# A change to a kernel

A Trainium2 kernel in raw Bass. Each change is traced through the code before it is run; then its result is given, and at the end why.

## The inputs

From the reference program:

~~~python
kernel_name = 'mk_adj_preln_d4_adj_256_df95b5'
~~~

The reference program's inputs, by name, type and shape:

~~~text
x: float32 [16, 1024, 256]
adj: int32 [16, 1024, 1024]
L0_gnn_Wq: float32 [256, 256]
L0_gnn_bq: float32 [256]
L0_gnn_Wk: float32 [256, 256]
L0_gnn_bk: float32 [256]
L0_gnn_Wv: float32 [256, 256]
L0_gnn_bv: float32 [256]
L0_gnn_Wo: float32 [256, 256]
L0_gnn_bo: float32 [256]
L1_gnn_W_msg: float32 [256, 256]
L1_gnn_W_upd: float32 [256, 256]
L1_gnn_bias: float32 [256]
L2_gnn_W: float32 [256, 256]
L2_gnn_a1: float32 [32]
L2_gnn_a2: float32 [32]
L2_gnn_edge_emb: float32 [50, 8]
L2_gnn_ln_gamma: float32 [256]
L2_gnn_ln_beta: float32 [256]
L3_gnn_W: float32 [256, 256]
L3_gnn_a: float32 [512, 1]
~~~

## The kernel

This version passes the check below. Parts that the changes do not touch are left out, as marked.

~~~python
from contextlib import ExitStack
import numpy as np
import concourse.bass as bass
from concourse import mybir
class Steps:
    def __init__(self, engine, semaphore):
        self.engine, self.semaphore, self.count = engine, semaphore, 0
    def did(self, instruction):
        instruction.then_inc(self.semaphore, 1)
        self.count += 1
        return self.count
    def after(self, count):
        self.engine.wait_ge(self.semaphore, count)
def build_program(nc, x_dram, adj_dram, w, out_dram):
    f32, f16, bf16, i32 = mybir.dt.float32, mybir.dt.float16, mybir.dt.bfloat16, mybir.dt.int32
    ALU, ACT, AX = mybir.AluOpType, mybir.ActivationFunctionType, mybir.AxisListType
    B, N, D = x_dram.shape
    P = 128
    NT = N // P
    DT = D // P
    H = 8
    HD = D // H
    HG = 4
    NG = H // HG
    NH = N // 512
# ... lines 26 to 31 left out
    STEP = 2.0 ** 60
# ... lines 33 to 35 left out
    EARLY = 4
# ... lines 37 to 39 left out
    SINGLES = 2
    PAIRS = (NT - SINGLES) // 2
    OPS = SINGLES + PAIRS
    ctx = ExitStack()
    with ctx:
        def sb(name, shape, dt):
            return ctx.enter_context(nc.sbuf_tensor(name, shape, dt))
# ... lines 47 to 49 left out
        hT = sb("hT", [P, DT, N], f32)
        adjN = sb("adjN", [P, NT, N], f16)
        adjT = sb("adjT", [P, NT, N], f16)
        maskN = sb("maskN", [P, NT, N], bf16)
        headpairs = sb("headpairs", [P, 8192], f32)
# ... lines 55 to 57 left out
        zbuf = sb("zbuf", [P, 3, N], f32)
        pbuf = sb("pbuf", [P, 3, N], f32)
        pairs16 = headpairs[:, :].bitcast(f16)
        QP = pairs16[:, 0:H * N].rearrange("p (h n) -> p h n", h=H)
        KP = pairs16[:, H * N:2 * H * N].rearrange("p (h n) -> p h n", h=H)
        MHW = 258
# ... lines 64 to 70 stand in the diff
        chosen = wide[:, :].bitcast(f16).rearrange("p (b t n) -> p b t n", b=2, t=NT)
        step = zbuf[:, :, :].bitcast(bf16).rearrange("p b (q n) -> p b q n", q=2)
        s1_rows = qkparts[0:2 * H, 0:N]
        bigV, smallV = x_next, V
        partH, partL = (m[:, :, :].bitcast(f16).rearrange("p t n -> p (t n)")[:, 0:NT * H * 2 * HW]
# ... lines 76 to 85 left out
        bv_b, bo_b, b1_b, gam_b, bet_b = (sb(n, [P, D], f32) for n in
                                          ("bv_b", "bo_b", "b1_b", "gam_b", "bet_b"))
        bq_c, bk_c = sb("bq_c", [P, DT], f32), sb("bk_c", [P, DT], f32)
        a2_b = sb("a2_b", [P, 2, HD], f32)
        edge_b = sb("edge_b", [P, H], f32)
        both = sb("both", [P, H], f32)
# ... lines 92 to 103 stand in the diff
        bcS = sb("bcS", [P, 2, P], f32)
        deg = sb("deg", [P, NT, 2], f32)
        gmax = sb("gmax", [P, 2 + NH], f32)
# ... lines 107 to 119 left out
        bank = [pair[i // 2][:, (i % 2) * 512:(i % 2) * 512 + 512] for i in range(8)]
# ... lines 121 to 123 left out
        with nc.Block() as block:
            @block.sync
            def _(sp):
                for name, dst in (("L0_gnn_Wq", wq), ("L0_gnn_Wk", wk), ("L0_gnn_Wv", wv),
                                  ("L0_gnn_Wo", wo), ("L1_gnn_W_msg", wmsg), ("L1_gnn_W_upd", wupd),
                                  ("L2_gnn_W", w2), ("L3_gnn_W", w3)):
                    sp.dma_start(dst[:, :, :], w[name].rearrange("(t p) n -> p t n", p=P)).then_inc(w_in, 16)
                sp.wait_ge(w_in, 8 * 16)
            @block.scalar
            def _(act):
# ... lines 134 to 149 left out
            def _(pool):
                nc.gpsimd.memset(nhalf[:, :], -0.5)
                nc.gpsimd.memset(two_c[:, :], 2.0)
                nc.gpsimd.memset(identF[:, :], 0.0).then_inc(ident_set, 1)
                nc.gpsimd.memset(identH[:, :], 0.0).then_inc(ident_set, 1)
# ... lines 155 to 160 left out
            def _(dve):
# ... lines 162 to 164 left out
                nc.vector.tensor_scalar(bq_c[:, :], bq_c[:, :], QSCALE, None, ALU.mult)
                nc.vector.tensor_scalar(bet_b[:, :], bet_b[:, :], -2.0, None, ALU.add)
                nc.vector.tensor_scalar(wq[:, :, :].rearrange("p t d -> p (t d)"),
# ... lines 168 to 173 stand in the diff
                            pbuf[:, c, k * D:(k + 1) * D].rearrange("p (h d) -> p h d", h=H),
                            w2[:, c, :].rearrange("p (h d) -> p h d", h=H),
                            a2_b[:, k, :].unsqueeze(1).to_broadcast([P, H, HD]), ALU.mult))
                        n = steps.did(nc.vector.tensor_tensor(
                            pbuf[:, c, (2 + k) * D:(3 + k) * D],
                            w3[:, c, :], zbuf[:, 0, k * D:(k + 1) * D], ALU.mult))
                steps.after(n)
                for c in range(DT):
                    for k in range(2):
                        nc.vector.tensor_reduce(wa2[:, c, k, :],
                                                pbuf[:, c, k * D:(k + 1) * D].rearrange("p (h d) -> p h d", h=H),
                                                AX.X, ALU.add)
# ... lines 186 to 192 stand in the diff
                 "msg_psum", "msg_hi", "msg_parts", "ones_set", "agg_psum", "upd_psum",
                 "s_rows", "s_cols", "wh_psum", "gmax_ready", "gmax_spread", "theta_ready", "t2_ready", "s1_row", "s1_out",
                 "exp_ready", "lifted", "small_ready", "big_ready", "small_hi", "big_hi", "den_hi", "den_lo",
                 "small_lo", "big_lo",
                 "share_psum", "share_copied", "step_ready", "m_ready", "m_used", "head_psum", "head_read",
                 "hout_ready", "shift0_ready", "shift3_ready", "shift4_ready", "z4_ready", "gamma_done", "y_ready", "y_exp",
                 "a3_psum", "f3_cols", "wh3_psum", "f3_ready", "a3_ready", "e3_ready", "b3_ready",
                 "wh3_copied", "flat_ready", "max_ready", "pu_ready", "g3_ready", "out3_psum", "o_exp",
                 "x_done0", "x_done1", "x_done2", "x_done3", "dve_steps", "out_written"]
        names += [f"adj_in{t}" for t in range(NT)] + [f"{of}_pairs{h}" for of in ("query", "key") for h in range(H)]
        names += [f"s1_in{h}" for h in range(H)]
        for L in range(5):
# ... lines 205 to 211 stand in the diff
            "pv_done": GROUPS, "rden_ready": GROUPS, "sums_spread": GROUPS, "sums_copied": GROUPS, "ctx_ready": GROUPS,
            "projected": NT, "x_done0": NT, "x_done1": NT, "x_done2": NT // 2, "x_done3": NT // 2,
            "masked": NT, "biased": 1, "adjT_psum": NT, "adjT_ready": NT,
            "msg_psum": NT // 2, "msg_hi": NT // 2, "msg_parts": NT // 2, "ones_set": 1, "agg_psum": NT, "upd_psum": NT,
            "s_rows": NH, "s_cols": 1, "wh_psum": NT // 2, "gmax_ready": 1, "gmax_spread": 1, "theta_ready": 1,
            "t2_ready": 1, "s1_row": NH, "exp_ready": 3, "lifted": 1, "small_ready": NT // 2, "big_ready": NT // 2,
# ... lines 218 to 228 left out
        for L in range(5):
            PER_BATCH.update({f"ln_var{L}": NT // 2, f"ln_rstd{L}": NT // 2, f"ln_x{L}": NT, f"ln_psum{L}": NT // 2,
                              f"hT_ready{L}": NT // 2})
        def at(name, b, count):
            return b * PER_BATCH[name] + count
        def unit(u):
# ... lines 235 to 254 stand in the diff
            for t in (2 * k, 2 * k + 1):
                n = steps.did(nc.vector.bn_aggr(meanvar[:, t, :], stats[:, t, :]))
            steps.after(n)
            nc.vector.tensor_scalar(vareps[:, 2 * k:2 * k + 2], meanvar[:, 2 * k:2 * k + 2, 1], EPS, None, ALU.add)\
                .then_inc(S[f"ln_var{L}"], 1)
        def norm_apply(dve, b, L, k, nodes):
            dve.wait_ge(S[f"ln_rstd{L}"], at(f"ln_rstd{L}", b, k + 1))
            for t in (2 * k, 2 * k + 1):
# ... lines 263 to 278 stand in the diff
        def norm_roots(pool, b, L):
            for k in range(NT // 2):
                norm_root(pool, b, L, k)
        def ln_pair(pe, b, L, k, to):
            for t in (2 * k, 2 * k + 1):
# ... lines 284 to 327 stand in the diff
            stack(sp, QP, (QH, QH, QL, QL), 0, S["query_pairs0"])
            sp.wait_ge(S["k_parts"], at("k_parts", b, NH))
            stack(sp, KP, (KH, KL, KH, KL), 0, S["key_pairs0"])
            for h in range(1, HG):
                stack(sp, QP, (QH, QH, QL, QL), h, S[f"query_pairs{h}"])
                stack(sp, KP, (KH, KL, KH, KL), h, S[f"key_pairs{h}"])
        def add_bias(pool, b):
# ... lines 335 to 337 left out
            nc.gpsimd.tensor_tensor(x_next[:, :, :], x_next[:, :, :],
                                    bo_b[:, :].unsqueeze(1).to_broadcast([P, NT, D]), ALU.add).then_inc(S["biased"], 1)
# ... lines 340 to 353 stand in the diff
                    sp.wait_ge(S["agg_psum"], at("agg_psum", b, NT))
                    for h in range(H):
                        sp.dma_start(s1_all[:, h, :], s1_dram[h, :].partition_broadcast(P))\
# ... lines 357 to 363 stand in the diff
                    for k in range(NT // 2):
                        sp.wait_ge(S["x_done3"], at("x_done3", b, k + 1))
                        sp.dma_start(out_r[:, 2 * k:2 * k + 2, :], x[:, 2 * k:2 * k + 2, :])\
                            .then_inc(S["out_written"], 16)
                sp.wait_ge(S["out_written"], at("out_written", B, 0))
            @block.gpsimd
            def _(pool):
                load_adjacency(pool, 0)
                norm_roots(pool, 0, 0)
# ... lines 373 to 379 stand in the diff
                        nc.gpsimd.tensor_tensor(xn[:, two, :], xn[:, two, :],
                                                bet_b[:, :].unsqueeze(1).to_broadcast([P, 2, D]), ALU.add)\
                            .then_inc(S["y_ready"], 1)
                    for k in range(NT // 2 + 2):
                        if k < NT // 2:
                            norm_root(pool, b, 4, k)
                        if k >= 2:
# ... lines 387 to 395 stand in the diff
            @block.scalar
            def _(act):
# ... lines 398 to 406 stand in the diff
                        act.wait_ge(S["z_ready"], at("z_ready", b, u + 1))
                        if u >= 3:
                            act.wait_ge(S["turned"], at("turned", b, 2 * (u - 3) + 2))
                        nc.scalar.activation(pbuf[:, u % 3, :], zbuf[:, u % 3, :], ACT.Exp, bias=nmax[:, u:u + 1],
                                             scale=-1.0, accum_out=den[:, HG * g + r:HG * g + r + 1])\
# ... lines 412 to 440 left out
                    for a in range(NT):
                        if a in (NT - 3, NT - 1):
                            hT_pair(act, b, 2, (a - NT + 3) // 2, 4 + (a - NT + 3) // 2)
                        if a == 0:
                            for h in range(H):
                                act.wait_ge(S[f"query_pairs{h}"], at(f"query_pairs{h}", b, 4 * 16))
                                act.wait_ge(S[f"key_pairs{h}"], at(f"key_pairs{h}", b, 4 * 16))
# ... lines 448 to 450 left out
                    def copy_rows(nh):
                        act.wait_ge(S["s_rows"], at("s_rows", b, nh + 1))
# ... lines 453 to 462 left out
                    def high(done, whole_part, at, k):
                        two = slice(2 * k, 2 * k + 2)
                        nc.scalar.activation(partH[:, two, :, at:at + HD],
                                             whole_part[:, two, :].rearrange("p t (h d) -> p t h d", h=H), ACT.Copy)\
                            .then_inc(done, 1)
# ... lines 468 to 470 left out
                    nc.scalar.activation(partH[:, :, :, HW + HD], v2[:, :, :], ACT.Copy).then_inc(S["den_hi"], 1)
                    act.wait_ge(S["lifted"], at("lifted", b, 1))
                    nc.scalar.activation(partH[:, :, :, HD], b2[:, 1, :, :], ACT.Copy).then_inc(S["den_hi"], 1)
# ... lines 474 to 481 left out
                    for g in range(H * PAIRS):
# ... lines 483 to 487 left out
                        if g >= 3:
                            done = g - 3
                            act.wait_ge(S["m_ready"], at("m_ready", b, done // PAIRS * OPS + SINGLES + done % PAIRS + 1))
                        for q in range(2):
                            last = nc.scalar.activation(step[:, g % 3, q, :], s1_all[:, h, :], ACT.Relu,
                                                        bias=theta[:, 1, j + q, h:h + 1], scale=STEP)
# ... lines 494 to 496 left out
                    def standardise(k):
                        act.wait_ge(S["shift4_ready"], at("shift4_ready", b, k + 1))
# ... lines 499 to 509 stand in the diff
                            .then_inc(S["y_exp"], 1)
                    for k in range(NT // 2 + 1):
                        if k < NT // 2:
# ... lines 513 to 521 stand in the diff
                    nc.scalar.activation(zbuf[:, 0, :], pair[0][:, :], ACT.Exp, bias=f3[:, 1:2])\
                        .then_inc(S["a3_ready"], 1)
# ... lines 524 to 534 left out
                    for k in range(NT // 2):
                        if k < 3:
                            flat(k)
# ... lines 538 to 554 stand in the diff
                            .then_inc(S["o_exp"], 1)
# ... lines 556 to 570 stand in the diff
                        for t in (2 * k, 2 * k + 1):
# ... lines 572 to 580 stand in the diff
                    def late_half(p, half):
                        if half == 0 and p < 6:
                            pe.wait_ge(S["v_ready"], at("v_ready", b, p - 1))
                        elif half == 0:
                            pe.wait_ge(S["q_parts"], at("q_parts", b, NH + p - 5))
                        last = query_key_half(p, half)
                        if half == 1:
                            last.then_inc(S["qk_psum"], 1)
                    def scores(u):
                        g, r = unit(u)
                        h, it = g // NT * HG + r, g % NT
                        if it == 0:
                            pe.wait_ge(S[f"query_pairs{h}"], at(f"query_pairs{h}", b, 4 * 16))
                            pe.wait_ge(S[f"key_pairs{h}"], at(f"key_pairs{h}", b, 4 * 16))
# ... lines 595 to 602 left out
                    def turn(u):
                        pe.wait_ge(S["p_ready"], at("p_ready", b, u + 1))
                        for half in range(2):
                            if u >= 1:
                                pe.wait_ge(S["pt_odd" if half else "pt_even"], at("pt_odd" if half else "pt_even", b, u))
# ... lines 608 to 612 left out
                    def weigh_values(g, quarter):
                        hg = g // NT
                        if quarter == 0:
                            pe.wait_ge(S["pt_even"], at("pt_even", b, units_until(g)))
                            pe.wait_ge(S["pt_odd"], at("pt_odd", b, units_until(g)))
                            if g < 2:
                                pe.wait_ge(S["k_parts"], at("k_parts", b, NH + g + 1))
                            else:
                                pe.wait_ge(S["ctx_ready"], at("ctx_ready", b, g - 1))
                            if g >= NT + 2:
                                pe.wait_ge(S["x_done0"], at("x_done0", b, g - NT - 1))
# ... lines 624 to 637 left out
                    def project_out(g):
                        it = g - NT
# ... lines 640 to 649 left out
                    for u in range(UNITS + 13):
                        if u == 2:
                            pe.wait_ge(S["v_ready"], at("v_ready", b, 2))
                        if u == 9:
                            pe.wait_ge(S["v_ready"], at("v_ready", b, NT // 2))
# ... lines 655 to 681 left out
                    for j in range(NT):
# ... lines 683 to 694 left out
                        project(bank[2 + j % 2][:, 0:D], 1, j, wupd).then_inc(S["upd_psum"], 1)
# ... lines 696 to 707 left out
                    def turn_scores(nh):
                        pe.wait_ge(S["s1_row"], at("s1_row", b, nh + 1))
# ... lines 710 to 742 left out
                    pe.wait_ge(S["s1_row"], at("s1_row", b, NH))
# ... lines 744 to 761 left out
                    for h in range(H - 1):
                        if h < 4:
                            pe.wait_ge(S["share_copied"], at("share_copied", b, 2 * h + 2))
                        else:
                            pe.wait_ge(S["head_read"], at("head_read", b, h // 2 - 1))
                        for j in range(NT):
                            if j < SINGLES:
                                pe.wait_ge(S["m_ready"], at("m_ready", b, h * OPS + j + 1))
                            elif (j - SINGLES) % 2 == 0:
                                pe.wait_ge(S["m_ready"], at("m_ready", b, h * OPS + SINGLES + (j - SINGLES) // 2 + 1))
                            for t in range(NT):
                                last = pick(h, j, t)
                            last.then_inc(S["m_used"], 1)
# ... lines 775 to 780 stand in the diff
                        for j in range(NT):
# ... lines 782 to 788 stand in the diff
                        last.then_inc(S["a3_psum"], 1)
                    def second_cols(t):
                        for c in range(DT):
                            last = nc.tensor.matmul(bank[2][:, t:t + 1], hT[:, c, t * P:(t + 1) * P],
                                                    wa3[:, c, 1:2], start=(c == 0), stop=(c == DT - 1))
                        return last
# ... lines 795 to 800 stand in the diff
                    pe.wait_ge(S["hT_ready3"], at("hT_ready3", b, 2))
                    first_rows(0)
                    ln_pair(pe, b, 3, 3, 7)
# ... lines 804 to 814 left out
                    for j in range(NT):
                        pe.wait_ge(S["g3_ready"], at("g3_ready", b, j + 1))
                        for i in range(NT):
                            last = nc.tensor.matmul(pair[i // 4][:, (i % 4) * D:(i % 4 + 1) * D], PU[:, j, i * P:(i + 1) * P],
                                                    V[:, j, :], start=(j == 0 and i % 2 == 0), stop=(j == NT - 1),
# ... lines 820 to 831 stand in the diff
                dve.wait_ge(S["x_in"], 16)
                for k in range(NT // 2):
                    norm_stats(dve, 0, steps, 0, k, x_next)
                for k in range(NT // 2):
# ... lines 836 to 843 stand in the diff
                    n = steps.did(nc.vector.scalar_tensor_tensor(xh, zbuf[:, k // 2, (k % 2) * 512:(k % 2 + 1) * 512],
                                                                 1.0, xh, ALU.min, ALU.add))
                    steps.after(n)
                    nc.vector.scalar_tensor_tensor(xh, bank[k], 0.0, xh, ALU.max, ALU.add).then_inc(S["x_done3"], 1)
                for b in range(B):
                    def values(k):
                        dve.wait_ge(S["v_psum"], at("v_psum", b, k + 1))
                        nc.vector.tensor_tensor(V[:, 2 * k:2 * k + 2, :], bank[4 + k].rearrange("p (t d) -> p t d", t=2),
                                                bv_b[:, :].unsqueeze(1).to_broadcast([P, 2, D]), ALU.add)\
                            .then_inc(S["v_ready"], 1)
                    def mask_and_max(u):
                        it = unit(u)[0] % NT
                        dve.wait_ge(S["scores"], at("scores", b, u + 1))
                        if u >= 3:
                            dve.wait_ge(S["p_ready"], at("p_ready", b, u - 2))
                        nc.vector.tensor_tensor_reduce(out=zbuf[:, u % 3, :], in0=pair[u % 2][:, :], in1=maskN[:, it, :],
                                                       scale=-1.0, scalar=3e38, op0=ALU.add, op1=ALU.min,
                                                       accum_out=nmax[:, u:u + 1]).then_inc(S["z_ready"], 1)
                    def turned_even(u):
                        g, r = unit(u)
# ... lines 864 to 868 left out
                    def inverse_sums(g):
                        dve.wait_ge(S["p_ready"], at("p_ready", b, units_until(g)))
                        nc.vector.reciprocal(rden[:, HG * g:HG * g + HG], den[:, HG * g:HG * g + HG]).then_inc(S["rden_ready"], 1)
                    def context(g):
                        hg, it = g // NT, g % NT
                        dve.wait_ge(S["sums_copied"], at("sums_copied", b, g + 1))
                        if g == 0:
                            dve.wait_ge(S["qk_psum"], at("qk_psum", b, 2 * DT * NH))
                        nc.vector.tensor_tensor(hT[:, hg, it * P:(it + 1) * P], bank[6 + g % 2][:, 0:P], bcS[:, g % 2, :],
                                                ALU.mult).then_inc(S["ctx_ready"], 1)
                    def residual0(it):
                        if it == 0:
                            dve.wait_ge(S["biased"], at("biased", b, 1))
                            dve.wait_ge(S["out_written"], at("out_written", b, 0))
                        dve.wait_ge(S["projected"], at("projected", b, it + 1))
                        nc.vector.tensor_tensor(x[:, it, :], bank[6 + it % 2][:, 256:256 + D], x_next[:, it, :], ALU.add)\
                            .then_inc(S["x_done0"], 1)
                        dve.wait_ge(S["x_done0"], at("x_done0", b, it + 1))
# ... lines 887 to 889 left out
                    for u in range(UNITS + 13):
# ... lines 891 to 906 left out
                        if u >= 15 and (u - 15) % HG == 0 and (u - 15) // HG >= NT:
                            it = (u - 15) // HG - NT
# ... lines 909 to 911 left out
                    nc.vector.memset(msgH[:, :, D:D + 1], 1.0).then_inc(S["ones_set"], 1)
                    for k in range(NT // 2):
                        dve.wait_ge(S["msg_hi"], at("msg_hi", b, k + 1))
                        nc.vector.tensor_tensor(msgL[:, 2 * k:2 * k + 2, :], bank[4 + k].rearrange("p (t d) -> p t d", t=2),
                                                msgH[:, 2 * k:2 * k + 2, 0:D], ALU.subtract).then_inc(S["msg_parts"], 1)
                    for j in range(NT):
# ... lines 918 to 931 left out
                        if j % 2 == 1:
# ... lines 933 to 938 stand in the diff
                        n = steps.did(nc.vector.reduce_max(gmax[0:2 * H, 2 + nh:3 + nh],
                                                           pair[0][0:2 * H, nh * 512:(nh + 1) * 512], AX.X))
                    steps.after(n)
                    n = steps.did(nc.vector.reduce_max(gmax[0:2 * H, 0:1], gmax[0:2 * H, 2:2 + NH], AX.X))
# ... lines 943 to 975 left out
                    def weigh(done, to, by, k):
                        two = slice(2 * k, 2 * k + 2)
                        nc.vector.tensor_tensor(to[:, two, :].rearrange("p t (h d) -> p (t h) d", h=H),
                                                bank[4 + k].rearrange("p (h d) -> p h d", h=2 * H),
                                                by[:, two, :].rearrange("p t h -> p (t h)").unsqueeze(2)
                                                .to_broadcast([P, 2 * H, HD]), ALU.mult).then_inc(done, 1)
                    def low(done, whole_part, at, k):
                        two = slice(2 * k, 2 * k + 2)
                        nc.vector.tensor_tensor(partL[:, two, :, at:at + HD],
                                                whole_part[:, two, :].rearrange("p t (h d) -> p t h d", h=H),
                                                partH[:, two, :, at:at + HD], ALU.subtract).then_inc(done, 1)
# ... lines 987 to 1004 left out
                    def choose_one(h, j):
# ... lines 1006 to 1009 left out
                        nc.vector.scalar_tensor_tensor(chosen[:, h % 2, j, :], s1_all[:, h, :], theta[:, 0, j, h:h + 1],
                                                       adjT[:, j, :], ALU.is_gt, ALU.mult).then_inc(S["m_ready"], 1)
                    def choose_two(h, q):
# ... lines 1013 to 1016 left out
                        nc.vector.tensor_tensor(chosen[:, h % 2, j:j + 2, :], step[:, g % 3, :, :], adjT[:, j:j + 2, :],
                                                ALU.min).then_inc(S["m_ready"], 1)
                    def gather_two(g):
# ... lines 1020 to 1024 left out
                        else:
                            dve.wait_ge(S["head_read"], at("head_read", b, g))
# ... lines 1027 to 1031 left out
                        nc.vector.tensor_tensor(share[:, :, hs, :], share[:, :, hs, :], risen[:, :, :, :], ALU.add)\
                            .then_inc(S["head_read"], 1)
                    def gather(h, half, ts):
# ... lines 1035 to 1037 left out
                        else:
                            dve.wait_ge(S["head_psum"], at("head_psum", b, half + 1))
                        dve.wait_ge(S["head_read"], at("head_read", b, H // 2 - 1 if h < H - 1 else H // 2 + half))
# ... lines 1041 to 1046 left out
                        nc.vector.tensor_tensor(share[:, ts, h, :], share[:, ts, h, :], risen[:, ts, 0, :], ALU.add)\
                            .then_inc(S["head_read"], 1)
# ... lines 1049 to 1056 left out
                    def finish_half(half):
                        ts = slice(half * 4, half * 4 + 4)
                        gather(H - 1, half, ts)
                        dve.wait_ge(S["head_read"], at("head_read", b, H // 2 + 1 + half))
# ... lines 1061 to 1098 left out
                    for k in range(1, HALVES + 2):
                        if k < HALVES:
                            residual2(k)
                        if 2 <= k < HALVES + 2:
# ... lines 1103 to 1114 stand in the diff
                    steps.after(n)
                    n = steps.did(nc.vector.reduce_max(f3[:, 0:1], f3[:, 3:3 + NH], AX.X))
                    steps.after(n)
                    n = steps.did(nc.vector.tensor_scalar(f3[:, 1:2], f3[:, 0:1], -1.0, None, ALU.mult))
                    nc.vector.tensor_scalar(f3[:, 2:3], f3[:, 0:1], -SLOPE, None, ALU.mult).then_inc(S["f3_ready"], 1)
# ... lines 1120 to 1126 left out
                    for j in range(NT):
                        dve.wait_ge(S["flat_ready"], at("flat_ready", b, j + 1))
                        nc.vector.scalar_tensor_tensor(PU[:, j, :], zbuf[:, 0, :], b3[:, j:j + 1], pbuf[:, j % 3, :],
                                                       ALU.mult, ALU.max).then_inc(S["max_ready"], 1)
# ... lines 1131 to 1137 left out
                        dve.wait_ge(S["wh3_copied"], at("wh3_copied", b, j // 2 + 1))
                        nc.vector.tensor_scalar(V[:, j, :], V[:, j, :], rden3[:, j:j + 1], None, ALU.mult)\
                            .then_inc(S["g3_ready"], 1)
                        if b + 1 < B and j >= 1:
# ... lines 1142 to 1149 stand in the diff
_WEIGHTS = ["L0_gnn_Wq", "L0_gnn_bq", "L0_gnn_Wk", "L0_gnn_bk", "L0_gnn_Wv", "L0_gnn_bv", "L0_gnn_Wo", "L0_gnn_bo",
            "L1_gnn_W_msg", "L1_gnn_W_upd", "L1_gnn_bias", "L2_gnn_W", "L2_gnn_a1", "L2_gnn_a2", "L2_gnn_edge_emb",
# ... lines 1152 to 1165 left out
~~~

## The check

Each version is built for the chip and then run in the instruction-level simulator with its race detector on. The run must end, and the outputs must be finite and agree with the reference within bounds. A version can fail by a data race, a semaphore race, a deadlock, NaN or inf, wrong values, a read of memory that it has not written, or a refusal by the build. The simulator fills memory that was never written with NaN and refuses most reads of bytes that still belong to an earlier tile.

## Change 1, to the kernel above

~~~diff
--- before.py
+++ after.py
@@ -64,7 +64,10 @@
         msgH = pairs16[:, 0:NT * MHW].rearrange("p (t d) -> p t d", t=NT)
         msgL = pairs16[:, NT * MHW:NT * MHW + NT * D].rearrange("p (t d) -> p t d", t=NT)
         s1_all = headpairs[:, :].rearrange("p (h n) -> p h n", h=H)
-        QH, QL, KH, KL = (adjT[:, k * DT:(k + 1) * DT, :] for k in range(4))
+        front_parts = pairs16[:, HG * N:H * N].rearrange("p (k n) -> p k n", k=4)
+        QH, QL, KH, KL = ((front_parts[:, k, :], adjT[:, k, :]) for k in range(4))
+        xn0 = headpairs[:, 0:NT * D].rearrange("p (t d) -> p t d", t=NT)
+        hT0 = headpairs[:, 3 * NT * D:4 * NT * D].rearrange("p (c n) -> p c n", c=DT)
         xn = qkparts[:, 0:NT * D].rearrange("p (t d) -> p t d", t=NT)
         x_next = qkparts[:, NT * D:2 * NT * D].rearrange("p (t d) -> p t d", t=NT)
         PT = wide[:, :].rearrange("p (b r t n) -> p b r t n", b=2, r=HG, t=NT)
@@ -92,12 +95,15 @@
         two_c = sb("two_c", [P, 1], f32)
         identF = sb("identF", [P, P], f32)
         identH = sb("identH", [P, P], f16)
+        minusH = sb("minusH", [P, P], f16)
         nhalf = sb("nhalf", [P, NT], f32)
         stats = sb("stats", [P, NT, 6], f32)
         meanvar = sb("meanvar", [P, NT, 2], f32)
         vareps = sb("vareps", [P, NT], f32)
         rstd = sb("rstd", [P, NT], f32)
         shifts = sb("shifts", [P, NT], f32)
+        meanvar0 = sb("meanvar0", [P, NT, 2], f32)
+        vareps0, rstd0, shifts0 = (sb(n, [P, NT], f32) for n in ("vareps0", "rstd0", "shifts0"))
         nmax = sb("nmax", [P, UNITS], f32)
         den = sb("den", [P, UNITS], f32)
         rden = sb("rden", [P, UNITS], f32)
@@ -168,6 +174,7 @@
                                         wq[:, :, :].rearrange("p t d -> p (t d)"), QSCALE, None, ALU.mult)
                 dve.wait_ge(ident_set, 4)
                 nc.vector.tensor_tensor(both[:, :], identF[:, 0:H], identF[:, H:2 * H], ALU.add)
+                nc.vector.tensor_scalar(minusH[:, :], identH[:, :], -1.0, None, ALU.mult)
                 for c in range(DT):
                     for k in range(2):
                         n = steps.did(nc.vector.tensor_tensor(
@@ -186,7 +193,7 @@
                         n = steps.did(nc.vector.tensor_reduce(wa3[:, c, k:k + 1],
                                                               pbuf[:, c, (2 + k) * D:(3 + k) * D], AX.X, ALU.add))
                 steps.after(n)
-        names = ["x_in", "q_parts", "k_parts", "v_ready", "qk_psum", "v_psum", "qk_high",
+        names = ["x_in", "x_seen", "qk_rest", "q_parts", "k_parts", "v_ready", "qk_psum", "v_psum", "qk_high",
                  "scores", "z_ready", "p_ready", "turned", "pt_even", "pt_odd", "pv_done", "rden_ready",
                  "sums_spread", "sums_copied", "ctx_ready", "projected",
                  "masked", "biased", "adjT_psum", "adjT_ready",
@@ -205,7 +212,7 @@
             names += [f"ln_var{L}", f"ln_rstd{L}", f"ln_x{L}", f"ln_psum{L}", f"hT_ready{L}"]
         S = {n: sem(n) for n in names}
         PER_BATCH = {
-            "x_in": 16, "s1_out": 16, "out_written": NT // 2 * 16,
+            "x_in": 16, "x_seen": 16, "qk_rest": EARLY, "s1_out": 16, "out_written": NT // 2 * 16,
             "q_parts": DT * NH, "k_parts": DT * NH, "qk_high": 2 * DT * NH, "qk_psum": 2 * DT * NH,
             "v_psum": NT // 2, "v_ready": NT // 2,
             "scores": UNITS, "z_ready": UNITS, "p_ready": UNITS, "turned": 2 * UNITS, "pt_even": UNITS, "pt_odd": UNITS,
@@ -235,20 +242,23 @@
             return (u % 2, u // 2) if u < 2 * HG else (u // HG, u % HG)
         def units_until(g):
             return 2 * HG - 1 if g == 0 else HG * (g + 1)
-        def load_nodes(sp, index):
-            sp.dma_start(x_next[:, :, :], x_dram[index].rearrange("(t p) d -> p t d", p=P)).then_inc(S["x_in"], 16)
+        def load_nodes(sp, index, done):
+            sp.dma_start(x_next[:, :, :], x_dram[index].rearrange("(t p) d -> p t d", p=P)).then_inc(done, 16)
         def load_adjacency(pool, index):
             for t in range(NT):
                 pool.dma_start(adjN[:, t, :], adj_dram[index, t * P:(t + 1) * P, :]).then_inc(S[f"adj_in{t}"], 16)
         def stack(engine, to, quarters, h, done):
             rows = slice(h % HG * HD, (h % HG + 1) * HD)
             for k, part in enumerate(quarters):
-                engine.dma_start(to[k * HD:(k + 1) * HD, h, :], part[rows, h // HG, :]).then_inc(done, 16)
+                engine.dma_start(to[k * HD:(k + 1) * HD, h, :], part[h // HG][rows, :]).then_inc(done, 16)
         def make_mask(dve, b, t):
             dve.wait_ge(S[f"adj_in{t}"], at(f"adj_in{t}", b, 16))
             nc.vector.tensor_scalar(maskN[:, t, :], adjN[:, t, :], 0.0, MASKED, ALU.is_equal, ALU.mult)\
                 .then_inc(S["masked"], 1)
+        def moments(L):
+            return (meanvar, vareps, rstd, shifts) if L else (meanvar0, vareps0, rstd0, shifts0)
         def norm_stats(dve, b, steps, L, k, nodes):
+            meanvar, vareps, _, _ = moments(L)
             for t in (2 * k, 2 * k + 1):
                 n = steps.did(nc.vector.bn_stats(stats[:, t, :], nodes[:, t, :]))
             steps.after(n)
@@ -263,16 +273,19 @@
                 nc.vector.tensor_scalar(xn[:, t, :], nodes[:, t, :], meanvar[:, t, 0:1], rstd[:, t:t + 1],
                                         ALU.subtract, ALU.mult).then_inc(S[f"ln_x{L}"], 1)
         def shift(dve, b, L, k):
+            meanvar, _, rstd, shifts = moments(L)
             two = slice(2 * k, 2 * k + 2)
             dve.wait_ge(S[f"ln_rstd{L}"], at(f"ln_rstd{L}", b, k + 1))
             nc.vector.scalar_tensor_tensor(shifts[:, two], meanvar[:, two, 0], -1.0, rstd[:, two],
                                            ALU.mult, ALU.mult).then_inc(S[f"shift{L}_ready"], 1)
         def normalise(act, b, L, k, nodes):
+            _, _, rstd, shifts = moments(L)
             act.wait_ge(S[f"shift{L}_ready"], at(f"shift{L}_ready", b, k + 1))
             for t in (2 * k, 2 * k + 1):
-                nc.scalar.activation(xn[:, t, :], nodes[:, t, :], ACT.Identity, bias=shifts[:, t:t + 1],
+                nc.scalar.activation((xn if L else xn0)[:, t, :], nodes[:, t, :], ACT.Identity, bias=shifts[:, t:t + 1],
                                      scale=rstd[:, t:t + 1]).then_inc(S[f"ln_x{L}"], 1)
         def norm_root(pool, b, L, k):
+            _, vareps, rstd, _ = moments(L)
             pool.wait_ge(S[f"ln_var{L}"], at(f"ln_var{L}", b, k + 1))
             nc.gpsimd.tensor_tensor(rstd[:, 2 * k:2 * k + 2], vareps[:, 2 * k:2 * k + 2], nhalf[:, 0:2], ALU.pow)\
                 .then_inc(S[f"ln_rstd{L}"], 1)
@@ -284,44 +297,55 @@
                 pe.wait_ge(S[f"ln_x{L}"], at(f"ln_x{L}", b, t + 1))
                 for c in range(DT):
                     last = nc.tensor.transpose(bank[to][:, c * 256 + (t % 2) * P:c * 256 + (t % 2 + 1) * P],
-                                               xn[:, t, c * P:(c + 1) * P], identF[:, :])
+                                               (xn if L else xn0)[:, t, c * P:(c + 1) * P], identF[:, :])
             last.then_inc(S[f"ln_psum{L}"], 1)
         def hT_pair(act, b, L, k, of):
             act.wait_ge(S[f"ln_psum{L}"], at(f"ln_psum{L}", b, k + 1))
-            nc.scalar.activation(hT[:, :, 2 * k * P:(2 * k + 2) * P], bank[of].rearrange("p (c n) -> p c n", c=DT),
+            nc.scalar.activation((hT if L else hT0)[:, :, 2 * k * P:(2 * k + 2) * P],
+                                 bank[of].rearrange("p (c n) -> p c n", c=DT),
                                  ACT.Relu).then_inc(S[f"hT_ready{L}"], 1)
         def query_key_half(p, half):
             c, isk, nh = p // 4, (p // 2) % 2, p % 2
             columns = slice(half * 256, half * 256 + 256)
             for k in range(DT):
                 last = nc.tensor.matmul(chunk_bank(p)[:, columns], (wk if isk else wq)[:, k, c * P:(c + 1) * P],
-                                        hT[:, k, nh * 512 + half * 256:nh * 512 + half * 256 + 256],
+                                        hT0[:, k, nh * 512 + half * 256:nh * 512 + half * 256 + 256],
                                         start=(k == 0 and half == 0), stop=(k == DT - 1), skip_group_check=True)
             return last
         def query_key_chunk(p):
             c, isk, nh = p // 4, (p // 2) % 2, p % 2
             for k in range(DT):
                 last = nc.tensor.matmul(chunk_bank(p), (wk if isk else wq)[:, k, c * P:(c + 1) * P],
-                                        hT[:, k, nh * 512:(nh + 1) * 512], start=(k == 0), stop=(k == DT - 1))
+                                        hT0[:, k, nh * 512:(nh + 1) * 512], start=(k == 0), stop=(k == DT - 1))
             return last
         def chunk_bank(p):
-            return bank[4 + p] if p < 4 else bank[6 + p % 2]
+            return bank[p] if p < EARLY else bank[6 + p % 2]
         def early_chunk(pe, b, p):
             pe.wait_ge(S["hT_ready0"], at("hT_ready0", b, 2 if p == 0 else NT // 2))
             query_key_chunk(p).then_inc(S["qk_psum"], 1)
         def high_part(act, b, p):
             c, isk, nh = p // 4, (p // 2) % 2, p % 2
             act.wait_ge(S["qk_psum"], at("qk_psum", b, p + 1))
-            if b > 0 and p == 0:
+            if b > 0 and p == EARLY:
                 act.wait_ge(S["pu_ready"], at("pu_ready", b - 1, NT))
-            nc.scalar.activation((KH if isk else QH)[:, c, nh * 512:(nh + 1) * 512], chunk_bank(p), ACT.Identity,
+            nc.scalar.activation((KH if isk else QH)[c][:, nh * 512:(nh + 1) * 512], chunk_bank(p), ACT.Identity,
                                  bias=(bk_c if isk else bq_c)[:, c:c + 1]).then_inc(S["qk_high"], 1)
+        def less_high(pe, b, p):
+            isk, nh = (p // 2) % 2, p % 2
+            pe.wait_ge(S["qk_high"], at("qk_high", b, p + 1))
+            nc.tensor.matmul(chunk_bank(p), minusH[:, :], (KH if isk else QH)[0][:, nh * 512:(nh + 1) * 512],
+                             start=False, stop=True, skip_group_check=True).then_inc(S["qk_rest"], 1)
+        def rest_part(act, b, p):
+            isk, nh = (p // 2) % 2, p % 2
+            act.wait_ge(S["qk_rest"], at("qk_rest", b, p + 1))
+            nc.scalar.activation((KL if isk else QL)[0][:, nh * 512:(nh + 1) * 512], chunk_bank(p), ACT.Identity,
+                                 bias=(bk_c if isk else bq_c)[:, 0:1]).then_inc(S["k_parts" if isk else "q_parts"], 1)
         def low_part(dve, b, p):
             c, isk, nh = p // 4, (p // 2) % 2, p % 2
             hi, lo, bias = (KH, KL, bk_c) if isk else (QH, QL, bq_c)
             n5 = slice(nh * 512, (nh + 1) * 512)
             dve.wait_ge(S["qk_high"], at("qk_high", b, p + 1))
-            nc.vector.scalar_tensor_tensor(lo[:, c, n5], chunk_bank(p), bias[:, c:c + 1], hi[:, c, n5],
+            nc.vector.scalar_tensor_tensor(lo[c][:, n5], chunk_bank(p), bias[:, c:c + 1], hi[c][:, n5],
                                            ALU.add, ALU.subtract).then_inc(S["k_parts" if isk else "q_parts"], 1)
         def stacks_front(sp, b):
             sp.wait_ge(S["q_parts"], at("q_parts", b, NH))
@@ -340,14 +364,21 @@
         with nc.Block() as block:
             @block.sync
             def _(sp):
-                load_nodes(sp, 0)
+                load_nodes(sp, 0, S["x_in"])
                 stacks_front(sp, 0)
                 for b in range(B):
                     sp.wait_ge(S["q_parts"], at("q_parts", b, DT * NH))
                     sp.wait_ge(S["k_parts"], at("k_parts", b, DT * NH))
+                    sp.wait_ge(S["v_psum"], at("v_psum", b, NT // 2))
+                    for h in range(HG):
+                        sp.wait_ge(S[f"query_pairs{h}"], at(f"query_pairs{h}", b, 4 * 16))
+                        sp.wait_ge(S[f"key_pairs{h}"], at(f"key_pairs{h}", b, 4 * 16))
                     for h in range(HG, H):
                         stack(sp, QP, (QH, QH, QL, QL), h, S[f"query_pairs{h}"])
                         stack(sp, KP, (KH, KL, KH, KL), h, S[f"key_pairs{h}"])
+                    if b + 1 < B:
+                        sp.wait_ge(S["x_done0"], at("x_done0", b, NT))
+                        load_nodes(sp, b + 1, S["x_seen"])
                     sp.wait_ge(S["s1_row"], at("s1_row", b, NH))
                     sp.dma_start(s1_dram[:, :], s1_rows[0:H, :]).then_inc(S["s1_out"], 16)
                     sp.wait_ge(S["s1_out"], at("s1_out", b, 16))
@@ -357,7 +388,7 @@
                             .then_inc(S[f"s1_in{h}"], 16)
                     if b + 1 < B:
                         sp.wait_ge(S["big_lo"], at("big_lo", b, NT // 2))
-                        load_nodes(sp, b + 1)
+                        load_nodes(sp, b + 1, S["x_in"])
                         sp.wait_ge(S["m_ready"], at("m_ready", b, H * OPS))
                         stacks_front(sp, b + 1)
                     out_r = out_dram[b].rearrange("(t p) d -> p t d", p=P)
@@ -373,7 +404,10 @@
                 add_bias(pool, 0)
                 for b in range(B):
                     norm_roots(pool, b, 1)
-                    norm_roots(pool, b, 2)
+                    for k in range(NT // 2):
+                        if b + 1 < B:
+                            norm_root(pool, b + 1, 0, k)
+                        norm_root(pool, b, 2, k)
                     def plus_beta(k):
                         two = slice(2 * k, 2 * k + 2)
                         pool.wait_ge(S["gamma_done"], at("gamma_done", b, k + 1))
@@ -387,9 +421,6 @@
                             plus_beta(k - 2)
                     norm_roots(pool, b, 3)
                     if b + 1 < B:
-                        pool.wait_ge(S["ln_x3"], at("ln_x3", b, NT))
-                        norm_roots(pool, b + 1, 0)
-                    if b + 1 < B:
                         pool.wait_ge(S["head_psum"], at("head_psum", b, 2))
                         load_adjacency(pool, b + 1)
                         add_bias(pool, b + 1)
@@ -398,9 +429,11 @@
                 for k in range(NT // 2):
                     normalise(act, 0, 0, k, x_next)
                 for k in range(NT // 2):
-                    hT_pair(act, 0, 0, k, 4 + k)
+                    hT_pair(act, 0, 0, k, k)
                 for p in range(EARLY):
                     high_part(act, 0, p)
+                for p in range(EARLY):
+                    rest_part(act, 0, p)
                 for b in range(B):
                     def exp_unit(u):
                         g, r = unit(u)
@@ -499,11 +532,27 @@
                         for t in (2 * k, 2 * k + 1):
                             nc.scalar.activation(xn[:, t, :], xn[:, t, :], ACT.Identity, bias=shifts[:, t:t + 1],
                                                  scale=rstd[:, t:t + 1]).then_inc(S["z4_ready"], 1)
+                    if b + 1 < B:
+                        act.wait_ge(S["x_in"], at("x_in", b + 1, 16))
+                        for k in range(NT // 2):
+                            normalise(act, b + 1, 0, k, x_next)
+                        act.wait_ge(S["m_ready"], at("m_ready", b, H * OPS))
+                        for k in range(NT // 2):
+                            hT_pair(act, b + 1, 0, k, k)
                     standardise(0)
+                    if b + 1 < B:
+                        high_part(act, b + 1, 0)
                     standardise(1)
+                    if b + 1 < B:
+                        high_part(act, b + 1, 1)
                     for k in range(NT // 2):
                         if k + 2 < NT // 2:
                             standardise(k + 2)
+                        if b + 1 < B and k < 2:
+                            high_part(act, b + 1, 2 + k)
+                        elif b + 1 < B:
+                            rest_part(act, b + 1, 2 * k - 4)
+                            rest_part(act, b + 1, 2 * k - 3)
                         act.wait_ge(S["y_ready"], at("y_ready", b, k + 1))
                         nc.scalar.activation(zbuf[:, k // 2, (k % 2) * 2 * D:(k % 2 + 1) * 2 * D],
                                              xn[:, 2 * k:2 * k + 2, :].rearrange("p t d -> p (t d)"), ACT.Exp, bias=two_c[:, :])\
@@ -513,9 +562,6 @@
                             normalise(act, b, 3, k, x)
                         if k >= 1:
                             hT_pair(act, b, 3, k - 1, 4 + k - 1)
-                    if b + 1 < B:
-                        for k in range(2):
-                            normalise(act, b + 1, 0, k, x_next)
                     act.wait_ge(S["f3_ready"], at("f3_ready", b, 1))
                     nc.scalar.activation(zbuf[:, 1, :], pair[0][:, :], ACT.Exp, bias=f3[:, 2:3], scale=SLOPE)\
                         .then_inc(S["a3_ready"], 1)
@@ -538,17 +584,8 @@
                         act.wait_ge(S["wh3_psum"], at("wh3_psum", b, k + 1))
                         nc.scalar.activation(V[:, 2 * k:2 * k + 2, :].rearrange("p t d -> p (t d)"), bank[4 + k], ACT.Copy)\
                             .then_inc(S["wh3_copied"], 1)
-                        if b + 1 < B and k < 2:
-                            normalise(act, b + 1, 0, 2 + k, x_next)
                     for j in range(3, NT):
                         flat(j)
-                        if b + 1 < B:
-                            if j in (4, 5):
-                                for k in (2 * j - 8, 2 * j - 7):
-                                    hT_pair(act, b + 1, 0, k, 4 + k)
-                    if b + 1 < B:
-                        for p in range(EARLY):
-                            high_part(act, b + 1, p)
                     for k in range(NT // 2):
                         act.wait_ge(S["out3_psum"], at("out3_psum", b, k + 1))
                         nc.scalar.activation(zbuf[:, k // 2, (k % 2) * 512:(k % 2 + 1) * 512], bank[k], ACT.Exp)\
@@ -556,15 +593,18 @@
             @block.tensor
             def _(pe):
                 for k in range(NT // 2):
-                    ln_pair(pe, 0, 0, k, 4 + k)
+                    ln_pair(pe, 0, 0, k, k)
+                pe.wait_ge(S["hT_ready0"], at("hT_ready0", 0, NT // 2))
                 for p in range(EARLY):
                     early_chunk(pe, 0, p)
+                for p in range(EARLY):
+                    less_high(pe, 0, p)
                 for b in range(B):
                     def project(out, L, t, weights):
                         if L > 0:
                             pe.wait_ge(S[f"hT_ready{L}"], at(f"hT_ready{L}", b, t // 2 + 1))
                         for c in range(DT):
-                            last = nc.tensor.matmul(out, hT[:, c, t * P:(t + 1) * P], weights[:, c, :],
+                            last = nc.tensor.matmul(out, (hT if L else hT0)[:, c, t * P:(t + 1) * P], weights[:, c, :],
                                                     start=(c == 0), stop=(c == DT - 1))
                         return last
                     def project_pair(L, k, weights, done):
@@ -572,9 +612,6 @@
                             last = project(bank[4 + k][:, (t % 2) * D:(t % 2 + 1) * D], L, t, weights)
                         last.then_inc(done, 1)
                     def values_half(k, half):
-                        if half == 0:
-                            part = "k_parts" if k >= 2 else "q_parts"
-                            pe.wait_ge(S[part], at(part, b, k % 2 + 1))
                         last = project(bank[4 + k][:, half * D:(half + 1) * D], 0, 2 * k + half, wv)
                         if half == 1:
                             last.then_inc(S["v_psum"], 1)
@@ -775,6 +812,10 @@
                         if h == 0:
                             for t in range(NT // 2, NT):
                                 shares(t)
+                    if b + 1 < B:
+                        pe.wait_ge(S["head_read"], at("head_read", b, H // 2 - 1))
+                        for k in range(NT // 2):
+                            ln_pair(pe, b + 1, 0, k, k)
                     pe.wait_ge(S["head_read"], at("head_read", b, H // 2 - 2))
                     pe.wait_ge(S["m_ready"], at("m_ready", b, H * OPS))
                     for t in range(NT):
@@ -782,7 +823,15 @@
                             last = pick(H - 1, j, t)
                         if t % 4 == 3:
                             last.then_inc(S["head_psum"], 1)
+                    if b + 1 < B:
+                        pe.wait_ge(S["hT_ready0"], at("hT_ready0", b + 1, NT // 2))
+                        for p in range(EARLY):
+                            early_chunk(pe, b + 1, p)
+                        for p in range(EARLY):
+                            less_high(pe, b + 1, p)
                     def first_rows(nh):
+                        if b + 1 < B:
+                            pe.wait_ge(S["q_parts"], at("q_parts", b + 1, NH))
                         for c in range(DT):
                             last = nc.tensor.matmul(pair[0][:, nh * 512:(nh + 1) * 512], wa3[:, c, 0:1].to_broadcast([P, P]),
                                                     hT[:, c, nh * 512:(nh + 1) * 512], start=(c == 0), stop=(c == DT - 1))
@@ -795,6 +844,8 @@
                     ln_pair(pe, b, 3, 0, 4)
                     ln_pair(pe, b, 3, 1, 5)
                     pe.wait_ge(S["hT_ready3"], at("hT_ready3", b, 1))
+                    if b + 1 < B:
+                        pe.wait_ge(S["k_parts"], at("k_parts", b + 1, NH))
                     second_cols(0)
                     second_cols(1)
                     ln_pair(pe, b, 3, 2, 6)
@@ -820,12 +871,6 @@
                                                     skip_group_check=True)
                             if j == NT - 1 and i % 2 == 1:
                                 last.then_inc(S["out3_psum"], 1)
-                        if b + 1 < B and j < 2:
-                            for k in (2 * j, 2 * j + 1):
-                                pe.wait_ge(S["wh3_copied"], at("wh3_copied", b, k + 1))
-                                ln_pair(pe, b + 1, 0, k, 4 + k)
-                        elif b + 1 < B and j < 2 + EARLY:
-                            early_chunk(pe, b + 1, j - 2)
             @block.vector
             def _(dve):
                 steps = Steps(dve, S["dve_steps"])
@@ -836,8 +881,6 @@
                     shift(dve, 0, 0, k)
                 for t in range(NT):
                     make_mask(dve, 0, t)
-                for p in range(EARLY):
-                    low_part(dve, 0, p)
                 def residual3(b, k):
                     xh = x[:, 2 * k:2 * k + 2, :].rearrange("p t d -> p (t d)")
                     dve.wait_ge(S["o_exp"], at("o_exp", b, k + 1))
@@ -933,6 +976,12 @@
                             norm_stats(dve, b, steps, 2, j // 2, x)
                         elif j >= 2:
                             norm_apply(dve, b, 2, j // 2 - 1, x)
+                        if b + 1 < B and j % 2 == 0:
+                            if j == 0:
+                                dve.wait_ge(S["x_seen"], at("x_seen", b, 16))
+                            norm_stats(dve, b + 1, steps, 0, j // 2, x_next)
+                        elif b + 1 < B:
+                            shift(dve, b + 1, 0, j // 2)
                     norm_apply(dve, b, 2, NT // 2 - 1, x)
                     for nh in range(NH):
                         dve.wait_ge(S["s1_row"], at("s1_row", b, nh + 1))
@@ -1103,12 +1152,6 @@
                             shift(dve, b, 3, k - 2)
                         if 1 <= k < HALVES + 1:
                             next_stats(k - 1)
-                    if b + 1 < B:
-                        dve.wait_ge(S["x_in"], at("x_in", b + 1, 16))
-                        for k in range(NT // 2):
-                            norm_stats(dve, b + 1, steps, 0, k, x_next)
-                        for k in range(NT // 2):
-                            shift(dve, b + 1, 0, k)
                     for nh in range(NH):
                         dve.wait_ge(S["a3_psum"], at("a3_psum", b, nh + 1))
                         n = steps.did(nc.vector.reduce_max(f3[:, 3 + nh:4 + nh], pair[0][:, nh * 512:(nh + 1) * 512], AX.X))
@@ -1142,8 +1185,6 @@
                             make_mask(dve, b + 1, j - 1)
                     if b + 1 < B:
                         make_mask(dve, b + 1, NT - 1)
-                        for p in range(EARLY):
-                            low_part(dve, b + 1, p)
                     dve.wait_ge(S["ln_x3"], at("ln_x3", b, NT))
                     for k in range(NT // 2):
                         residual3(b, k)
~~~

### Trace

1. Hunks in order.
- Views: QH/QL/KH/KL become pairs of rows, in `front_parts` (headpairs) for c=0 and `adjT[:, k, :]` for c=1; new `xn0` and `hT0` in headpairs.
- New `minusH`, `meanvar0`, `vareps0`, `rstd0`, `shifts0`; `minusH` is written in the setup block.
- New semaphores `x_seen` (16 per batch) and `qk_rest` (EARLY=4).
- Helpers: `load_nodes` takes its semaphore; `stack` indexes the pair; `moments(L)` picks the statistics; L=0 uses `xn0`/`hT0`; early chunks move to banks 0–3; `less_high` and `rest_part` are new.
- SP: more waits before the stacks for h 4–7, and an extra load of x_next on `x_seen`.
- Pool: layer-0 roots of b+1 interleave with layer-2 roots.
- ACT and PE: b+1's layer-0 front moves from the tail of b to around head 7.
- DVE: statistics of b+1 move into the j loop; early `low_part` is dropped.

2. Headpairs map in f32 columns, N=1024, H=8, NT=8, D=256: `xn0` 0–2048 (QP heads 0–3); `front_parts` is f16 4096–8192, so f32 2048–4096 (QP heads 4–7); KP heads 0–3 are 4096–6144; `hT0` 6144–8192 (KP heads 4–7). s1_all head h is h*1024 onward: xn0 is heads 0,1, front_parts 2,3, hT0 6,7. The four regions are disjoint.

3. Does a front stack overwrite xn0 too soon? It waits q_parts NH=2, which comes from rest_part 1, after qk_rest, chunk and `hT_ready0` NT//2; all transposes of xn0 precede those. Closed.

4. Do stacks 4–7 overwrite live data? QP 4–7 covers front_parts, whose DMA readers are waited by `query_pairs{h}` and `key_pairs{h}` at 64 for h 0–3. KP 4–7 covers hT0; its PE readers are chunks (all parts at 4) and values (`v_psum` at 4). The sources of stacks 4–7 are adjT rows 0–3, which do not overlap the destination. Closed.

5. Arithmetic. The chunk starts the 512-column bank with start=True at k=0, so every column's written bit is set. `less_high` then adds minusH.T @ QH with start=False, giving q−QH; rest_part adds the bias, giving q+bias−QH, the old low part. Operands are both f16, output f32 PSUM, 512 columns. The accumulation rule on the Trainium skill's PSUM page holds, since no other start hits bank p in between. `less_high(p)` waits qk_high p+1, so ACT has finished reading bank p; rest_part waits qk_rest p+1. minusH is written on DVE before the statistics whose chain reaches PE through ACT. Closed.

6. Could q_parts be met by the wrong increments? ACT gives 1–2 (rest_part 0,1), DVE gives 3–4 (`low_part` 4,5). low_part(4) needs qk_high 5, from high_part(4), which ACT runs after every rest_part of that batch; the skill calls that engine strict FIFO. k_parts has the same form. `late_half` p=6 waits 3 and p=7 waits 4, still DVE's. Ordered.

7. x_next. `x_seen` load waits x_done0 NT, whose increments come from the adds that read x_next. DVE waits x_seen at b*16+16; b=0 gives 16. bigV is x_next, and DVE writes it after its own statistics reads; the x_in load waits big_lo, after big_hi's reads. The second load restores raw x before ACT's normalise waits x_in at b+1. add_bias's own wait is left out, but it needed ln_x0 already. Whether another alias of that half of qkparts lives in between is in left-out lines.

8. Interleave of DVE and Pool. j=0: statistics L0 k=0. j=1: statistics L2 k=0, then shift L0 k=0, needing Pool's first root. j=2: apply L2 k=0 needs Pool's second root, whose ln_var2 came at j=1; then statistics L0 k=1. j=7: statistics L2 k=3, then shift L0 k=3. Pool serves root0 k, root2 k in the same order, so no cycle. `stats` rows are shared, but each norm_stats waits its bn_aggr. rstd0 and shifts0 are separate from layers 1–4, so removing the `ln_x3` wait is covered; their old ACT reads lie behind ln_x0, PE and later DVE work.

9. ACT writes xn0 over s1_all heads 0,1 before m_ready 40. Its step loop ends at g=23, done=20: 20//3*5+2+2+1=35, so DVE's reads of heads 0–6 are finished; the same wait covers ACT's own reads of those heads, through `step_ready`. SP's writes to KP 0–3 follow m_ready too. Closed.

10. Banks 0–3 during head 7. pick's bank is left out. The waits show a four-head rotation: h=4 waits head_read 1 (heads 0,1 read), h=6 and h=7 wait 2 (heads 2,3 read). So heads 4,5 take the banks of 0,1, and heads 6,7 the others; layer 0 of b+1 uses banks 0–3 after head_read 3, when heads 4,5 are read. That banks 0–3 are theirs is an inference from the rotation, not a printed line.

11. Can PE and DVE wait on each other there? PE wants head_read 3 and ln_x0 of b+1 before head 7. gather_two(2) needs heads 4,5 picked; choose for head 7 reuses `chosen[h % 2]` of head 5, already picked. ACT's normalise needs x_in (SP after big_lo) and shift0_ready (j loop). hT_pair needs m_ready 40, none of it from PE's head 7. PE then issues head_psum before waiting hT_ready0, so DVE's shift4 for `standardise(0)` can follow. No cycle in the printed lines.

12. ACT tail: high 0 and 1 after standardise 0 and 1, high 2 and 3 at k=0,1; rest 0,1 at k=2 and 2,3 at k=3. PE issues all four chunks, then each less_high after its high part. y_ready does not depend on PE's later work. Closed.

13. Layer 3: first_rows writes banks 0,1 after q_parts(b+1) 2, so rest 0,1 have read them; second_cols writes bank 2 after k_parts(b+1) 2. out3 writes bank 3 later. ln_pair L3 uses 4–7, free of early chunks. ACT's rest parts come before its layer-3 work, so these waits are met.

14. Values lose a wait. It protected banks 4–7 from early low_part reads, now absent. In b+1, g3_ready for all j implies wh3_copied for all four, so banks 4–7 are drained. `project` L=0 reads hT0, which PE itself waited through hT_ready0. Scores' banks 0–3: query_pairs0 and key_pairs0 lie behind rest 0–3; the guard against residual3's reads is in left-out lines, and was needed before, since low_part preceded residual3 on DVE.

15. high_part(4) waits `pu_ready` of b−1 before writing adjT; c=0 parts no longer touch adjT. The adjacency copy at a==0 waits all pairs at 64 before reuse. Closed.

16. Space grows about 416 bytes per partition; the total cannot be formed.

17. No fault stands. The riskiest access is ln_pair of b+1 into banks 0–3 before head 7, closed by `pe.wait_ge(S["head_read"], at("head_read", b, H // 2 - 1))` given the rotation; next is xn0 over s1_all, closed by the m_ready 35 wait. The forecast is a pass, with the left-out bank map and qkparts aliases as residual doubt.

Verdict before the run: it passes the check (chance of passing: 77 in 100).

### Result

The version failed with a data race.

~~~text
RaceCondition: Single-core race (core 0)
READ(maskN) without proper synchronization with prior op WRITE(maskN) which is DVE instruction #46, but this READ is only synchronized with DVE instructions through #45.
Prior Instruction I-68455 : DVE TensorScalarPtr wait:S[adj_in0]>=16 out=[dt.bfloat16@maskN_set:[[8192, 128], [1, 1024]]] in=[dt.float16@adjN_set:[[8192, 128], [1, 1024]], 0, -1000000000000000000000000000000] op0=AluOpType.is_equal reverse0=False op1=AluOpType.mult reverse1=False apply_transpose=False is_tensor_scalar_addr=False is_scalar_tensor_tensor=False is_tensor_tensor_scan=False negate_second_output=False  update:S[masked]++1
Current Instruction I-68473 : DVE TENSOR_TENSOR_REDUCE_ADD_MIN wait:S[scores]>=1 out=[dt.float32@zbuf_set:[[3072, 128], [1, 1024]], dt.float32@nmax_set:[[64, 128], [1, 1]]] in=[dt.float32@quad0_set:[[2048, 128], [1, 1024]], dt.bfloat16@maskN_set:[[8192, 128], [1, 1024]], 300000000000000000000000000000000000000, -1] isa_opcode=174 verify=True op_name=TENSOR_TENSOR_REDUCE_ADD_MIN rd1_en=True subdim=0 shape=CustomDveShape.TTSS imm2=0.0 row=1 perf_max=0 stateful=False 
~~~

## Trying a fix

In the message, write #46 is `make_mask(dve, 0, 0)`: its wait is `adj_in0` at 16 and it increments `masked`. The READ is `mask_and_max(0)`, whose wait is `scores` at 1 and whose known DVE progress ends at #45. The masks follow the last `shift(dve, 0, 0, k)`. Before the change, `low_part` for p 0 to 3 followed them on DVE, and its `q_parts` and `k_parts` increments led through SP's stacks and PE to `scores`. The change deletes those calls; ACT's `rest_part` supplies the increments, with no link to the masks. Batch b+1 loses the same link after `make_mask(dve, b + 1, NT - 1)`. The first reader needs completion of all NT masks. A `masked` wait at `u == 0` in `mask_and_max` serves both places and covers all later units.

~~~diff
--- before.py
+++ after.py
@@ -897,4 +897,6 @@
                     def mask_and_max(u):
                         it = unit(u)[0] % NT
+                        if u == 0:
+                            dve.wait_ge(S["masked"], at("masked", b, NT))
                         dve.wait_ge(S["scores"], at("scores", b, u + 1))
                         if u >= 3:
~~~

`masked` rises by NT per batch, so the target (b+1)*NT counts exactly the masks that DVE issued before this wait. It closes the missing edge for batch 0 and for every later batch, and cannot deadlock on later DVE work. No space is added. The remaining risk is a second fault behind the first: banks 0 to 3 during head 7, an alias of `x_next`, or the mixed ACT and DVE increments of `q_parts`, partly resting on left-out lines. Chance of passing: 77 in 100.

The patched version passed the check.

The pass confirms that the `masked` wait closes the reported race, and that no other fault stops the check; the patched version was not run on a chip. The patch cures the fault for the check and keeps the change.

"The first reader needs completion of all NT masks" is false: unit 0 reads row 0 only. "Closes the missing edge for batch 0 and for every later batch" is false: after batch 0, `steps.after(n)` in `residual3` follows the new masks.

## Why change 1 failed

The rule comes from the message. A DVE read of `maskN` needs a proven order after the DVE write, and issue order on the engine is not enough. Until change 1, the increments of `low_part`, issued after the masks on DVE, gave `scores` that proof.

On the chip, the Trainium skill's Vector engine page says DRAIN does not make same-engine read-after-write safe, but that in its measurements one intervening DVE op removed the stale read. Seven masks stand between this write and read, so the case measured there, with nothing in between, is not this one.

On a chip. Only the checker objects to this; by the code and the pages no harm to the result on a chip follows (not run).

The trace in hindsight. No step visited `maskN`. Step 1 recorded "early `low_part` is dropped", and step 14 treated the removal only as freeing PSUM: "It protected banks 4–7 from early low_part reads, now absent." It did not list what the deleted increments carried.

`mask_and_max` is printed in the failing version with waits on `scores` and, from unit 3, `p_ready`, and none on `masked`. Following `scores` back through `query_pairs0`, `q_parts`, `qk_rest`, `qk_high`, `qk_psum`, `hT_ready0`, `ln_psum0` and `ln_x0` ends at `shift0_ready`, before the masks.

Step 6 checked who increments `q_parts`, but not which earlier DVE work those increments had vouched for. Steps 9 and 16 recount correctly (35 and 416). Step 17's "No fault stands" and its forecast of a pass are false, and neither access that it calls riskiest is the one that the run reported. The patched version leaves both as they were and passes.

To carry over. When a change moves a semaphore's increments from one engine to another, list the earlier instructions of the old engine that those increments vouched for, including that engine's own later reads of what it wrote.
